# A change to a kernel

A Trainium2 kernel in raw Bass. Each change is traced through the code before it is run; then its result is given, and at the end why.

## The inputs

From the reference program:

~~~python
kernel_name = 'mk_xattn_ffn_d1_seqx_r2_7bd3d2'
~~~

The reference program's inputs, by name, type and shape:

~~~text
x: float32 [4, 1024, 1024]
ctx_2048: float32 [4, 1024, 1024]
mask_BxS2_ik0: int32 [4, 1024]
L0_xattn_Wq: float32 [1024, 1024]
L0_xattn_bq: float32 [1024]
L0_xattn_Wk: float32 [1024, 1024]
L0_xattn_bk: float32 [1024]
L0_xattn_Wv: float32 [1024, 1024]
L0_xattn_bv: float32 [1024]
L0_xattn_Wo: float32 [1024, 1024]
L0_xattn_bo: float32 [1024]
L0_xattn_ln_gamma: float32 [1024]
L0_xattn_ln_beta: float32 [1024]
L0_xattn_residual_scale: float32 []
L0_ffn_gate_weight: float32 [64, 1024]
L0_ffn_w_gate: float32 [64, 1024, 384]
L0_ffn_w_up: float32 [64, 1024, 384]
L0_ffn_w_down: float32 [64, 384, 1024]
~~~

## The kernel

This version passes the check below. Parts that the changes do not touch are left out, as marked.

~~~python
from contextlib import ExitStack
import math
import numpy as np
import concourse.bass as bass
from concourse import mybir
F32, F32R = mybir.dt.float32, mybir.dt.float32r
I32, U32 = mybir.dt.int32, mybir.dt.uint32
ALU, ACT, AX = mybir.AluOpType, mybir.ActivationFunctionType, mybir.AxisListType
P = 128
HD = 64
HALF = 512
TOPK = 8
W = 32
G = P // W
# ... lines 15 to 19 left out
class Scope:
# ... lines 21 to 23 left out
    def sb(self, name, shape, dt=F32):
        return self.stack.enter_context(self.nc.sbuf_tensor(f"{self.name}_{name}", shape, dt))
    def ps(self, name, shape, dt=F32):
        return self.stack.enter_context(self.nc.psum_tensor(f"{self.name}_ps_{name}", shape, dt))
    def sem(self, name):
        self.sems.append(self.nc.alloc_semaphore(f"{self.name}_{name}"))
        return self.sems[-1]
# ... lines 31 to 33 left out
def f32(ap):
    return ap.bitcast(F32)
def grouped(rows, s):
    n = rows.shape[1] // G
    return rows[:, s * n:(s + 1) * n, :].rearrange("o (j a) i -> a (o j) i", a=W)
def in_chunks(rows):
    return rows.rearrange("p (j s a) -> p j s a", s=G, a=W)
def by_quarter(rows):
# ... lines 42 to 53 stand in the diff
    STORES = (4, 1, 4)
    with ExitStack() as st:
        s = Scope(nc, st, "proj")
        w_raw = s.sb("w_raw", [P, PIECES, CP, HALF])
        w_hi, w_lo = s.sb("w_hi", [P, C, H], F32R), s.sb("w_lo", [P, C, H], F32R)
        a_raw = s.sb("a_raw", [P, C, HALF])
# ... lines 60 to 82 stand in the diff
        def blocks(eng, body):
            for p in (K, V, Q):
                body(p, 0, 0)
                with eng.Fori(0, NB // 2 - 1) as i:
                    body(p, i, 1)
                    body(p, i + 1, 0)
                body(p, NB // 2 - 1, 1)
        def is_first(t2, b):
            return known(t2) and b == 0
        def is_last(t2, b):
            return known(t2) and b == 1
        def following(p, t2, b):
            if is_last(t2, b):
                return (p + 1, 0, 0) if p < Q else None
            return (p, t2 + b, 1 - b)
# ... lines 98 to 104 stand in the diff
            m = piece(p, half, k)
            if m >= PIECES:
                eng.wait_ge(w_lo_done, m - PIECES + 1)
            rows = weights[p][k * CP * P:(k + 1) * CP * P, half * HALF:(half + 1) * HALF]
# ... lines 109 to 122 stand in the diff
            return slice(half * HALF, (half + 1) * HALF)
        with nc.Block() as block:
            @block.gpsimd
# ... lines 126 to 140 stand in the diff
                    load_weights(pool, K, 1, k)
                def body(p, t2, b):
                    after = following(p, t2, b)
                    if after is None:
# ... lines 145 to 151 stand in the diff
                            load_weights(pool, p + 1, 0, k)
                    if p < Q and is_last(t2, b):
                        for k in range(PIECES):
                            load_weights(pool, p + 1, 1, k)
                blocks(pool, body)
            @block.sync
            def _(sp):
                for k in range(PIECES):
                    load_weights(sp, K, 0, k)
                def load_x(j, jb):
                    sp.dma_start(xin[:, jb], x[bass.ds(j * P, P), :]).then_inc(x_in[jb], 16)
                load_x(0, 0)
# ... lines 164 to 170 stand in the diff
                        sp.dma_start(vst[bass.ds((2 * t2 + b) * HALF + r * P, P), h0:h0 + HALF // HD, :],
                                     f32(vo[:, q]).rearrange("p h two d -> p h (two d)")).then_inc(stored[q], 16)
                        return
                    cols = columns(b)
                    for hh in range(2):
                        bh = t2 * NH + 2 * g + hh
                        for k, tile in enumerate((o_hi, o_lo)):
                            if p == K:
                                dst = kst[bass.ds(bh, 1), k * HD:(k + 1) * HD, cols]
                            else:
# ... lines 181 to 202 stand in the diff
                    m = piece(p, half, k)
                    if m < PIECES:
                        act.wait_ge(w_first_in[k], 16)
                    else:
                        act.wait_ge(w_in[k], 16 * (m // PIECES))
# ... lines 208 to 221 stand in the diff
                    nc.scalar.activation(o_hi[:, q], acc[:, g % BANKS], ACT.Identity,
                                         bias=(bias_k if p == K else bias_q)[:, g:g + 1]).then_inc(o_hi_done, 1)
# ... lines 224 to 234 stand in the diff
                act.wait_ge(bias_in, 48)
                act.wait_ge(eps_ready, 1)
                def body(p, t2, b):
                    after = following(p, t2, b)
# ... lines 239 to 245 stand in the diff
                        if after and g < PIECES:
                            high(*after, g)
                        if is_last(t2, b) and after and g in (3, 4):
                            weights_high(p + 1, 0, 2 * (g - 3))
# ... lines 250 to 258 stand in the diff
                def weights_low(p, half, k):
                    dve.wait_ge(w_hi_done, piece(p, half, k) + 1)
                    where = (slice(None), chunks(k), columns(half))
# ... lines 262 to 271 stand in the diff
                        dve.wait_ge(o_hi_done, n + 1)
                        nc.vector.tensor_tensor(vo[:, q, :, 1], v32[:, q].rearrange("p (h d) -> p h d", d=HD),
                                                f32(vo[:, q, :, 0]), ALU.subtract).then_inc(o_lo_done, 1)
                        return
                    dve.wait_ge(o_hi_done, n + 1)
                    nc.vector.scalar_tensor_tensor(
                        out=o_lo[:, q], in0=acc[:, g % BANKS], scalar=(bias_k if p == K else bias_q)[:, g:g + 1], in1=f32(o_hi[:, q]),
                        op0=ALU.add, op1=ALU.subtract).then_inc(o_lo_done, 1)
                def layernorm(t2, b, g):
                    j, jb = norm_tile(t2, b, g), g // 2 % 2
                    dve.wait_ge(x_in[jb], 16 * (LN // 2 * (2 * t2 + b) + g // 4 + 1))
                    for h in range(HV):
                        nc.vector.bn_stats(stats[:, jb, h], xin[:, jb, columns(h)]).then_inc(stats_done, 1)
                    dve.wait_ge(stats_done, HV * (j + 1))
                    dve.sem_inc(dve_passed, 1)
                    nc.vector.bn_aggr(mv[:, jb], stats[:, jb]).then_inc(mv_done, 1)
                    dve.wait_ge(std_done, j + 1)
# ... lines 289 to 296 stand in the diff
                    low(K, 0, 0, k)
                    weights_low(K, 0, k)
                dve.wait_ge(bias_in, 48)
                def body(p, t2, b):
                    after = following(p, t2, b)
# ... lines 302 to 308 stand in the diff
                        if after and g < PIECES:
                            low(*after, g)
                        if is_last(t2, b) and after and g in (3, 4):
                            weights_low(p + 1, 0, 2 * (g - 3))
                            weights_low(p + 1, 0, 2 * (g - 3) + 1)
                        if p == K and g % 2 == 0:
                            layernorm(t2, b, g)
                blocks(dve, body)
            @block.tensor
# ... lines 318 to 326 stand in the diff
                                pe.wait_ge(a_lo_done, n * PIECES + c // CP + 1)
                            if is_first(t2, b) and r == 0 and c % CP == 0:
                                pe.wait_ge(w_lo_done, piece(p, half, c // CP) + 1)
                            if p == V:
                                hi, lo = (a[:, b, c, r * P:(r + 1) * P] for a in (a_hi, a_lo))
                                mhi, mlo = (w[:, c, columns(half)] for w in (w_hi, w_lo))
                            else:
                                hi, lo = (w[:, c, g * P:(g + 1) * P] for w in (w_hi, w_lo))
                                mhi, mlo = a_hi[:, b, c], a_lo[:, b, c]
                            o_ = acc[:, g % BANKS]
                            nc.tensor.matmul(o_, hi, mhi, start=(c == 0), stop=False)
# ... lines 338 to 353 stand in the diff
    NH, C, HV = NHB // B, S // P, S // HALF
    NPAIR = NHB // 2
    with ExitStack() as st:
# ... lines 357 to 363 left out
        H = NH * HD
# ... lines 365 to 376 left out
        stored = [s.sem(f"stored{i}") for i in range(2)]
        w_in, w_hi_done, w_lo_done = s.sem("w_in"), s.sem("w_hi_done"), s.sem("w_lo_done")
        sums_in, inverted, inverses_stored, first_in = s.sem("sums_in"), s.sem("inverted"), s.sem("inverses_stored"), s.sem("first_in")
        ctx_v = ctxst.rearrange("(c p) t -> p c t", p=P)
# ... lines 381 to 387 left out
        with nc.Block() as block:
            @block.sync
            def _(sp):
                sp.dma_start(m_int[:], mask).then_inc(mask_in, 16)
                def load_scores(i, bt, b):
                    bh = bt * NH + 2 * i + b
                    sp.dma_start(f32(kt[:, b]), kst[bass.ds(bh, 1)].rearrange("o p t -> (o p) t")).then_inc(kq_in[b], 16)
# ... lines 395 to 398 left out
                def load_values(i, bt, b):
                    for k in range(2):
                        src = vst_v[bt, :, :, bass.ds(2 * i + b, 1), k * HD:(k + 1) * HD]
# ... lines 402 to 431 left out
                for b in range(2):
                    sp.dma_start(x_t[:, b], x[b * P:(b + 1) * P, :]).then_inc(first_in, 16)
                    sp.dma_start(c_raw[:, b], ctx_v[:, :, b * P:(b + 1) * P]).then_inc(first_in, 16)
                    for k in range(2):
                        src = rsums[b].rearrange("(c k) n -> k c n", k=2)[k].partition_broadcast(HD)
# ... lines 437 to 464 left out
            def _(pe):
                def scores(pair, u):
# ... lines 467 to 472 left out
                    for h in range(HV):
                        cols = slice(h * HALF, (h + 1) * HALF)
                        nc.tensor.matmul(sc[:, u % 2, cols], kt[:, b, c * P:(c + 1) * P], qh[:, b, cols], start=True, stop=False)
                        last = nc.tensor.matmul(sc[:, u % 2, cols], kt[:, b, c * P:(c + 1) * P], ql[:, b, cols], start=False, stop=True)
                    last.then_inc(scores_done, 1)
                def values(pair, u, first):
# ... lines 479 to 484 left out
                    for h in range(HV):
# ... lines 486 to 488 left out
                        last = nc.tensor.matmul(o[:, b, cols], stationary(b, c, 1), p_hi[:, u % 2, cols], start=False, stop=(c == C - 1))
# ... lines 490 to 529 left out
            def _(dve):
# ... lines 531 to 543 left out
                for b in range(2):
                    z = (1 - b) * HD
                    nc.vector.memset(f32(v[:, b, :, z:z + HD]), float(np.float32(1.0 + 1e-8)))
                    last = nc.vector.memset(f32(v[:, b, :, z + 2 * HD:z + 3 * HD]), 0.0)
# ... lines 548 to 588 left out
def output_pass(nc, ctxst, sums, rsums, w_hi, w_lo, c_raw, r_t, x_t, bo, gamma, beta, rscale, x, gateT, acc, h2st, table, dir_sb, raw_first, w_first):
    H, T = ctxst.shape
    C, NT, E, HV = H // P, T // P, gateT.shape[1], H // HALF
    NCOL = 3
    n_at, base_at, last_at, row_at = directory(E)
    with ExitStack() as st:
# ... lines 595 to 605 left out
        rs_raw, rs_sb, eps = s.sb("rs_raw", [P, 1]), s.sb("rs", [P, 1]), s.sb("eps", [P, 1])
        ident, ones, before = s.sb("ident", [P, P]), s.sb("ones", [P, P]), s.sb("before", [P, P])
        ones_rows = s.sb("ones_rows", [P, P], F32R)
        stats, mv, std, rstd = s.sb("stats", [P, 2, HV, 6]), s.sb("mv", [P, 2, 2]), s.sb("std", [P, 2, 1]), s.sb("rstd", [P, 2, 1])
# ... lines 610 to 614 left out
        row_e, record = s.sb("row_e", [P, E]), s.sb("record", [P, 2, TOPK, 2])
        fill, zeros = s.sb("fill", [P, P, 2]), s.sb("zeros", [P, P])
        tile_id, cmp, started = s.sb("tile_id", [P, NCOL]), s.sb("cmp", [P, NCOL, E]), s.sb("started", [P, NCOL])
        first_of, row_f, row_i = s.sb("first_of", [P, NCOL]), s.sb("row_f", [P, NCOL]), s.sb("row_i", [P, NCOL], I32)
        cnt, tiles_i, tiles_f, upto, base = s.sb("cnt", [P, E]), s.sb("tiles_i", [P, E], I32), s.sb("tiles_f", [P, E]), s.sb("upto", [P, E]), s.sb("base", [P, E])
        o = s.ps("o", [P, 2, H])
        tps, lps, pps = s.ps("tps", [P, C, P]), s.ps("lps", [P, HALF]), s.ps("pps", [P, HALF])
        sums_in, inverted, inverses_stored = s.sem("sums_in"), s.sem("inverted"), s.sem("inverses_stored")
        c_in, x_in = [s.sem(f"c_in{i}") for i in range(2)], [s.sem(f"x_in{i}") for i in range(2)]
# ... lines 624 to 628 left out
        t_done, h2T_done, logits_done, diff_done, e8_done = s.sem("t_done"), s.sem("h2T_done"), s.sem("logits_done"), s.sem("diff_done"), s.sem("e8_done")
        route_step, mask_done, record_done, pos_done, slot_step, slot_done = s.sem("route_step"), s.sem("mask_done"), s.sem("record_done"), s.sem("pos_done"), s.sem("slot_step"), s.sem("slot_done")
        stored, scattered = [s.sem(f"stored{i}") for i in range(2)], [s.sem(f"scattered{i}") for i in range(2)]
# ... lines 632 to 635 left out
        ctx_v = ctxst.rearrange("(c p) t -> p c t", p=P)
# ... lines 637 to 640 left out
        def known(v):
            return isinstance(v, int)
# ... lines 643 to 656 left out
        with nc.Block() as block:
# ... lines 658 to 664 left out
                def load_x(i, b):
                    sp.dma_start(x_t[:, b], x[bass.ds(i * P, P), :]).then_inc(x_in[b], 16)
# ... lines 667 to 750 left out
            def _(pe):
# ... lines 752 to 766 left out
                def transpose(j, b):
                    pe.wait_ge(h2_done, j + 1)
                    for c in range(C):
                        last = nc.tensor.transpose(tps[:, c], h2[:, b, c * P:(c + 1) * P], ident[:])
                    last.then_inc(t_done, 1)
                def logits_of(j):
# ... lines 773 to 777 left out
                    for c in range(C):
                        last = nc.tensor.matmul(lps[:, 0:E], h2T[:, c], gate_sb[:, c], start=(c == 0), stop=(c == C - 1))
# ... lines 780 to 983 left out
def experts_pass(nc, h2st, hst, table, dir_sb, raw_first, w_gate, w_up, w_down, acc):
    E, H, I = w_gate.shape
    C, CI, HV = H // P, I // P, H // HALF
    n_at, base_at, last_at, row_at = directory(E)
    NDIR = dir_sb.shape[1]
    MAX_TILES = NDIR - row_at - 1
    with ExitStack() as st:
        s = Scope(nc, st, "moe")
        raw_g, raw_u = raw_first
        raw_d = s.sb("raw_d", [P, CI, H])
        gu_hi, gu_lo = s.sb("gu_hi", [P, 2, 2, C, I], F32R), s.sb("gu_lo", [P, 2, 2, C, I], F32R)
# ... lines 995 to 999 left out
        rec_g, rec_w, rec_s = s.sb("rec_g", [P, G, 2]), s.sb("rec_w", [P, 2]), s.sb("rec_s", [P, 2])
        group, rows = s.sb("group", [P, 1]), s.sb("rows", [P, G], I32)
        hidden_g = s.sb("hidden_g", [P, G, I // G])
        gate_ps, up_ps, hT_ps = s.ps("gate", [P, HALF]), s.ps("up", [P, HALF]), s.ps("hT", [P, G * P])
        turned, y_ps = s.ps("turned", [P, H]), s.ps("y", [P, H])
# ... lines 1005 to 1010 left out
        raw_in = [s.sem(f"raw_in{i}") for i in range(3)]
        ready, zeroed, pool_passed, sp_passed = s.sem("ready"), s.sem("zeroed"), s.sem("pool_passed"), s.sem("sp_passed")
        rows_done, turned_done, hidden_stored, hidden_in = s.sem("rows_done"), s.sem("turned_done"), s.sem("hidden_stored"), s.sem("hidden_in")
        act_passed = s.sem("act_passed")
        w_hi_done, w_lo_done = s.sem("w_hi_done"), s.sem("w_lo_done")
        rec_g_in, rec_w_in, rec_s_in, gathered, added = s.sem("rec_g_in"), s.sem("rec_w_in"), s.sem("rec_s_in"), s.sem("gathered"), s.sem("added")
        xT_hi_done, xT_lo_done = s.sem("xT_hi_done"), s.sem("xT_lo_done")
# ... lines 1018 to 1031 stand in the diff
                body(1, 1, True, True)
            with eng.Fori(1 if peel else 0, E // 2 - 1) as h:
                body(2 * h, 0, True, True)
                body(2 * h + 1, 1, True, True)
            body(E - 2, 0, True, False)
            body(E - 1, 1, False, False)
        def expert_tiles(eng, e, first_tile, tile):
            n = eng.value_load(dir_sb[0:1, bass.ds(n_at + e, 1)], min_val=1, max_val=REGION // P)
            base = eng.value_load(dir_sb[0:1, bass.ds(base_at + e, 1)], min_val=0, max_val=MAX_TILES - 64)
            first_tile(base)
            with eng.If(n > 1):
                with eng.Fori(1, n) as j:
                    tile(base + j)
        with nc.Block() as block:
            @block.sync
            def _(sp):
                def record_groups(rows):
                    for k in range(G):
                        sp.dma_start(rec_g[k * W:(k + 1) * W], rows.rearrange("(g b) w -> b g w", b=W)).then_inc(rec_g_in, 16)
                record_groups(table[REGION:REGION + P, :])
                sp.dma_start(rec_w[:], table[REGION:REGION + P, :]).then_inc(rec_w_in, 16)
                for loaded in raw_in[:2]:
                    sp.sem_inc(loaded, 16)
                sp.sem_inc(hidden_stored, 16)
                sp.sem_inc(hidden_in, 16 * G)
                for k in range(G):
                    sp.dma_start(raw_d[k * W:(k + 1) * W], grouped(w_down[0:1], k)).then_inc(raw_in[2], 16)
                last_tile = sp.value_load(dir_sb[0:1, last_at:last_at + 1], min_val=E - 1, max_val=MAX_TILES - 2)
# ... lines 1060 to 1062 left out
                def record(dst, t, sem):
                    sp.dma_start(dst[:], record_rows(t)).then_inc(sem, 16)
                for t in range(3):
                    sp.wait_ge(rows_done, t + 1)
                    record_groups(record_rows(t + 1))
                def tile(t, is_first=False):
                    sp.wait_ge(hidden_done, t + 2)
                    sp.wait_ge(hidden_in, 16 * G * (t + 1))
# ... lines 1071 to 1086 stand in the diff
                def expert(e, b, has_next, has_second):
                    expert_tiles(sp, e, lambda t: tile(t, isinstance(e, int) and e == 0), tile)
                experts(sp, expert, peel=True)
                sp.wait_ge(added, 16 * last_tile + 16)
                record(rec_s, last_tile, rec_s_in)
                sp.wait_ge(rec_w_in, 16 * last_tile + 32)
                sp.sem_inc(sp_passed, 1)
                sp.wait_ge(rec_g_in, 16 * G * last_tile + 5 * 16 * G)
                sp.sem_inc(sp_passed, 1)
                sp.wait_ge(gathered, 16 * G * last_tile + 4 * 16 * G)
                sp.sem_inc(sp_passed, 1)
                sp.wait_ge(added, 16 * last_tile + 32)
                sp.sem_inc(sp_passed, 1)
            @block.gpsimd
            def _(pool):
                last_tile = pool.value_load(dir_sb[0:1, last_at:last_at + 1], min_val=E - 1, max_val=MAX_TILES - 2)
                def gather(t):
                    pool.wait_ge(rec_g_in, 16 * G * (t + 1))
                    pool.wait_ge(turned_done, t)
                    pool.sem_inc(pool_passed, 1)
                    nc.gpsimd.tensor_scalar(rows[:], rec_g[:].bitcast(I32)[:, :, 0], float(G), group[:], ALU.mult, ALU.add).then_inc(rows_done, 1)
                    pool.wait_ge(rows_done, t + 1)
                    pool.sem_inc(pool_passed, 1)
                    for g in range(G):
                        nc.gpsimd.indirect_dma_start(
                            out=tokens[:, g * (H // G):(g + 1) * (H // G)], out_offset=None, in_=h2_quarters,
                            in_offset=bass.IndirectOffsetOnAxis(ap=rows[:, g:g + 1], axis=0)).then_inc(gathered, 16)
                def add(t):
                    pool.wait_ge(rec_s_in, 16 * (t + 2))
                    pool.sem_inc(pool_passed, 1)
                    pool.wait_ge(y_done, t + 3)
                    pool.sem_inc(pool_passed, 1)
                    nc.gpsimd.indirect_dma_start(
                        out=acc[:, :], out_offset=bass.IndirectOffsetOnAxis(ap=rec_s[:].bitcast(I32)[:, 0:1], axis=0),
                        in_=y[:], in_offset=None, compute_op=ALU.add).then_inc(added, 16)
                pool.wait_ge(ready, G)
                gather(0)
                nc.gpsimd.memset(f32(d_lo[:, 1]), 0.0).then_inc(zeroed, 1)
# ... lines 1125 to 1132 stand in the diff
                def down(t, b):
                    pe.wait_ge(hT_lo_done, t + 2)
                    pe.wait_ge(y_done, t + 2)
                    for h in range(HV):
                        cols = slice(h * HALF, (h + 1) * HALF)
                        for c in range(CI):
                            nc.tensor.matmul(y_ps[:, cols], hT_hi[:, c], d_hi[:, b, c, cols], start=(c == 0), stop=False)
                            nc.tensor.matmul(y_ps[:, cols], hT_hi[:, c], d_lo[:, b, c, cols], start=False, stop=False)
                            last = nc.tensor.matmul(y_ps[:, cols], hT_lo[:, c], d_hi[:, b, c, cols], start=False, stop=(c == CI - 1))
                    last.then_inc(down_done, 1)
                def tile(t, b, b_before, e=None):
                    pe.wait_ge(xT_lo_done, t + 1)
# ... lines 1145 to 1152 stand in the diff
                        last.then_inc(gu_done, 1)
                    down(t - 1, b_before)
                    if e is not None:
                        pe.wait_ge(w_lo_done, PIECES * e + PIECES)
                pe.wait_ge(zeroed, 3)
                def expert(e, b, has_next, has_second):
# ... lines 1159 to 1164 stand in the diff
                def split(e, b, lo, hi):
                    for n, (raw, loaded, high, low) in enumerate(pieces(b)):
                        if lo <= n < hi:
                            act.wait_ge(loaded, (16 * G if loaded is raw_in[2] else 16) * (e + 1))
                            nc.scalar.copy(high, raw).then_inc(w_hi_done, 1)
                def tokens_high(t):
                    act.wait_ge(turned_done, t + 1)
                    if not (isinstance(t, int) and t == 0):
                        act.wait_ge(gu_done, 2 * t)
                    nc.scalar.copy(by_group(xT_hi), xT_ps).then_inc(xT_hi_done, 1)
                def output(t, is_first=False):
                    act.wait_ge(down_done, t + 2)
# ... lines 1177 to 1215 stand in the diff
                last_tile = act.value_load(dir_sb[0:1, last_at:last_at + 1], min_val=E - 1, max_val=MAX_TILES - 2)
                output(last_tile)
            @block.vector
            def _(dve):
                def split(e, b, lo, hi):
                    for n, (raw, loaded, high, low) in enumerate(pieces(b)):
                        if lo <= n < hi:
                            dve.wait_ge(w_hi_done, PIECES * e + n + 1)
                            nc.vector.tensor_tensor(low, raw, f32(high), ALU.subtract).then_inc(w_lo_done, 1)
# ... lines 1225 to 1227 left out
                def turn_tokens(t):
# ... lines 1229 to 1231 left out
                    nc.vector.transpose(turned[:], tokens[:]).then_inc(turned_done, 1)
# ... lines 1233 to 1236 left out
                def tile(t, e=None, b=None):
                    dve.wait_ge(silu_done, t + 1)
                    dve.wait_ge(gu_done, 2 * t + 2)
                    dve.wait_ge(hidden_stored, 16 * (t + 1))
                    dve.wait_ge(rec_w_in, 16 * (t + 1))
# ... lines 1242 to 1255 stand in the diff
                for k in range(G):
                    nc.vector.memset(group[k * W:(k + 1) * W], float(k)).then_inc(ready, 1)
# ... lines 1258 to 1267 stand in the diff
                        expert_tiles(dve, e, lambda t: tile(t, e + 1, 1 - b), tile)
                        split(e + 1, 1 - b, GU, PIECES)
                    else:
                        expert_tiles(dve, e, tile, tile)
                experts(dve, expert)
def cross_attention_and_experts(nc, x, ctxT, mask, wqT, bq, wkT, bk, wvT, bv, woT, bo, gamma, beta, rscale,
                                gateT, w_gate, w_up, w_down, out):
    H, T = ctxT.shape
    B, E = mask.shape[1], w_gate.shape[0]
# ... lines 1277 to 1288 stand in the diff
        raw_first = [raw[:, k * (H // P) * I:(k + 1) * (H // P) * I].rearrange("p (c i) -> p c i", i=I) for k in range(2)]
        dir_sb = first.sb("dir", [1, directory(E)[-1] + 1 + 3 * P], I32)
        with ExitStack() as st:
            ahead = Scope(nc, st, "ahead")
# ... lines 1293 to 1298 left out
def kernel(**inputs):
# ... lines 1300 to 1303 left out
    B, S, H = x.shape
    T = B * S
    def transposed(name):
        return given[name].reshape(-1, H).T
# ... lines 1308 to 1333 left out
~~~

## The check

Each version is built for the chip and then run in the instruction-level simulator with its race detector on. The run must end, and the outputs must be finite and agree with the reference within bounds. A version can fail by a data race, a semaphore race, a deadlock, NaN or inf, wrong values, a read of memory that it has not written, or a refusal by the build. The simulator fills memory that was never written with NaN and refuses most reads of bytes that still belong to an earlier tile.

## Change 1, to the kernel above

~~~diff
--- before.py
+++ after.py
@@ -42,12 +42,13 @@
     return rows.rearrange("p (s j a) -> p j s a", s=G, a=W)
 def row_broadcast(dram_row, n):
     return dram_row.broadcast_to([P, n])
-def projections_pass(nc, ctxT, x, wkT, wvT, wqT, bk, bv, bq, xnT, kst, vst, qst):
+def projections_pass(nc, ctxT, x, wkT, wvT, wqT, bk, bv, bq, xnst, kst, vst, qst):
     H, T = ctxT.shape
     C = H // P
     NB = T // HALF
     NH = H // HD
-    G, BANKS, PIECES, LN = C, 4, 4, HALF // P
+    ROUNDS, BANKS, PIECES, LN = C, 4, 4, HALF // P
+    GROUPS = HALF // W
     CP = C // PIECES
     HV = H // HALF
     K, V, Q = range(3)
@@ -60,23 +61,24 @@
         a_hi, a_lo = s.sb("a_hi", [P, 2, C, HALF], F32R), s.sb("a_lo", [P, 2, C, HALF], F32R)
         o, v32 = s.sb("o", [P, 2, 2 * HALF], F32R), s.sb("v32", [P, 2, HALF])
         bias_k, bias_q, bias_v = s.sb("bias_k", [P, C]), s.sb("bias_q", [P, C]), s.sb("bias_v", [P, H])
-        xin, xn, xT = s.sb("xin", [P, 2, H]), s.sb("xn", [P, 2, H]), s.sb("xT", [P, 2, C, P])
+        rows = s.sb("rows", [P, 4, H])
+        xin, xn = rows[:, 0:2], rows[:, 2:4]
+        xg = rows[:].rearrange("p q n -> p (q n)").rearrange("p (g n) -> p g n", g=GROUPS)
         stats, mv = s.sb("stats", [P, 2, HV, 6]), s.sb("mv", [P, 2, 2])
-        std, rstd, eps, ident = s.sb("std", [P, 2, 1]), s.sb("rstd", [P, 2, 1]), s.sb("eps", [P, 1]), s.sb("ident", [P, P])
-        acc, tps = s.ps("acc", [P, BANKS, HALF]), s.ps("tps", [P, 2, C, P])
+        std, rstd, eps = s.sb("std", [P, 2, 1]), s.sb("rstd", [P, 2, 1]), s.sb("eps", [P, 1])
+        acc = s.ps("acc", [P, BANKS, HALF])
         o_hi, o_lo = o[:, :, 0:HALF], o[:, :, HALF:2 * HALF]
         vo = o[:].rearrange("p q (h two d) -> p q h two d", two=2, d=HD)
         w_first_in, w_in, a_in = [s.sem(f"w_first_in{k}") for k in range(PIECES)], [s.sem(f"w_in{k}") for k in range(PIECES)], [s.sem(f"a_in{k}") for k in range(PIECES)]
-        x_in, xT_stored = [s.sem(f"x_in{b}") for b in range(2)], [s.sem(f"xT_stored{b}") for b in range(2)]
-        bias_in, eps_ready, zeroed, ident_ready = s.sem("bias_in"), s.sem("eps_ready"), s.sem("zeroed"), s.sem("ident_ready")
+        x_in, xn_stored = [s.sem(f"x_in{b}") for b in range(2)], [s.sem(f"xn_stored{b}") for b in range(2)]
+        bias_in, eps_ready, xg_in = s.sem("bias_in"), s.sem("eps_ready"), s.sem("xg_in")
         w_hi_done, w_lo_done, a_hi_done, a_lo_done = s.sem("w_hi_done"), s.sem("w_lo_done"), s.sem("a_hi_done"), s.sem("a_lo_done")
         stats_done, mv_done, std_done, rstd_done = s.sem("stats_done"), s.sem("mv_done"), s.sem("std_done"), s.sem("rstd_done")
-        xn_done, t_done, xT_done = s.sem("xn_done"), s.sem("t_done"), s.sem("xT_done")
+        xn_done, turned_done = s.sem("xn_done"), s.sem("turned_done")
         product_done, v32_done, o_hi_done, o_lo_done = s.sem("product_done"), s.sem("v32_done"), s.sem("o_hi_done"), s.sem("o_lo_done")
         stored = [s.sem(f"stored{q}") for q in range(2)]
         dve_passed, sp_passed = s.sem("dve_passed"), s.sem("sp_passed")
-        sources = [src.rearrange("(c p) t -> p c t", p=P) for src in (ctxT, ctxT, xnT)]
-        xnT_v = sources[Q]
+        ctx_v = ctxT.rearrange("(c p) t -> p c t", p=P)
         weights = (wkT, wvT, wqT)
         def known(v):
             return isinstance(v, int)
@@ -98,7 +100,7 @@
         def number(p, t2, b):
             return p * NB + 2 * t2 + b
         def stores_before(p, t2, b, g):
-            return 16 * (sum(STORES[i] * NB * G // 2 for i in range(p)) + STORES[p] * ((2 * t2 + b) * (G // 2) + g // 2))
+            return 16 * (sum(STORES[i] * NB * ROUNDS // 2 for i in range(p)) + STORES[p] * ((2 * t2 + b) * (ROUNDS // 2) + g // 2))
         def piece(p, half, k):
             return (2 * p + half) * PIECES + k
         def load_weights(eng, p, half, k):
@@ -109,14 +111,16 @@
             eng.dma_start(w_raw[:, k], rows.rearrange("(c p) n -> p c n", p=P)).then_inc(w_in[k] if m >= PIECES else w_first_in[k], 16)
         def norm_tile(t2, b, g):
             return LN * (2 * t2 + b) + g // 2 if g % 2 == 0 else None
-        def transposed_tile(p, t2, b, g):
-            if g % 2 == 0 or p == Q or p == V and not (is_first(t2, b) and g == 1) or p == K and is_first(t2, b) and g == 1:
-                return None
-            if p == V:
-                return LN * NB - 1
-            return LN * (2 * t2 + b) + (g - 3) // 2
-        def stored_tiles(p, t2, b, g):
-            return LN // 2 * (NB if p == V else 2 * t2 + b) + (g - 3) // 2 // 2
+        def turned(p, k):
+            raw = a_raw[:, chunks(k)]
+            if p < Q:
+                return raw
+            return raw.rearrange("p c t -> p (c t)").rearrange("p (g c b) -> p c g b", g=GROUPS, b=W)
+        def split(p, tile, b, k):
+            piece = tile[:, b, chunks(k)]
+            if p < Q:
+                return piece
+            return piece.rearrange("p c (g b) -> p c g b", b=W)
         def chunks(k):
             return slice(k * CP, (k + 1) * CP)
         def columns(half):
@@ -126,15 +130,18 @@
             def _(pool):
                 def load(p, t2, b):
                     n, t = number(p, t2, b), 2 * t2 + b
+                    if p == Q:
+                        if not is_first(t2, b):
+                            pool.wait_ge(turned_done, PIECES * t)
+                        for k in range(P // W):
+                            part = xnst[bass.ds(t * HALF, HALF), k * (H * W // P):(k + 1) * (H * W // P)]
+                            pool.dma_start(xg[k * W:(k + 1) * W], part.rearrange("(g b) n -> b g n", b=W)).then_inc(xg_in, 16)
+                        return
                     for k in range(PIECES):
                         if not (known(n) and n == 0):
                             pool.wait_ge(a_lo_done, (n - 1) * PIECES + k + 1)
-                        pool.dma_start(a_raw[:, chunks(k)], sources[p][:, chunks(k), bass.ds(t * HALF, HALF)]).then_inc(a_in[k], 16)
+                        pool.dma_start(a_raw[:, chunks(k)], ctx_v[:, chunks(k), bass.ds(t * HALF, HALF)]).then_inc(a_in[k], 16)
                 load(K, 0, 0)
-                nc.gpsimd.memset(ident[:], 0.0).then_inc(zeroed, 1)
-                pool.wait_ge(zeroed, 1)
-                nc.gpsimd.affine_select(out=ident[:], in_=ident[:], compare_op=ALU.not_equal, fill=1.0, base=0,
-                                        pattern=[[-1, P]], channel_multiplier=1).then_inc(ident_ready, 1)
                 for dst, src in ((bias_k, bk), (bias_q, bq), (bias_v, row_broadcast(bv, H))):
                     pool.dma_start(dst[:], src).then_inc(bias_in, 16)
                 for k in range(PIECES):
@@ -145,7 +152,7 @@
                         return
                     if p == V and is_last(t2, b):
                         for j in range(2):
-                            pool.wait_ge(xT_stored[j], 16 * LN * NB // 2)
+                            pool.wait_ge(xn_stored[j], 16 * LN * NB // 2)
                     load(*after)
                     if p < Q and is_first(t2, b):
                         for k in range(PIECES):
@@ -164,7 +171,7 @@
                 load_x(1, 1)
                 def store(p, t2, b, g):
                     n, q = number(p, t2, b), g % 2
-                    sp.wait_ge(o_lo_done, n * G + g + 1)
+                    sp.wait_ge(o_lo_done, n * ROUNDS + g + 1)
                     if p == V:
                         half, r = g // LN, g % LN
                         h0 = half * (HALF // HD)
@@ -181,22 +188,18 @@
                                 dst = qst[bass.ds(bh, 1), k, :, cols]
                             sp.dma_start(dst.rearrange("o d t -> (o d) t"), f32(tile[hh * HD:(hh + 1) * HD, q])).then_inc(stored[q], 16)
                 def body(p, t2, b):
-                    for g in range(G):
+                    for g in range(ROUNDS):
                         store(p, t2, b, g)
-                        if p == K and g % 2 == 0 and not (is_last(t2, b) and g // 2 + 2 >= LN):
-                            j = norm_tile(t2, b, g)
+                        if p == K and g % 2 == 0:
+                            j, jb = norm_tile(t2, b, g), g // 2 % 2
                             sp.wait_ge(xn_done, j + 1)
                             sp.sem_inc(sp_passed, 1)
-                            load_x(j + 2, g // 2 % 2)
-                        j = transposed_tile(p, t2, b, g)
-                        if j is not None:
-                            jb = (g - 3) // 2 % 2
-                            sp.wait_ge(xT_done, j + 1)
-                            sp.sem_inc(sp_passed, 1)
-                            sp.dma_start(xnT_v[:, :, bass.ds(j * P, P)], xT[:, jb]).then_inc(xT_stored[jb], 16)
+                            sp.dma_start(xnst[bass.ds(j * P, P), :], xn[:, jb]).then_inc(xn_stored[jb], 16)
+                            if not (is_last(t2, b) and g // 2 + 2 >= LN):
+                                load_x(j + 2, jb)
                 blocks(sp, body)
                 for q in range(2):
-                    sp.wait_ge(stored[q], 16 * sum(STORES) * NB * G // 2)
+                    sp.wait_ge(stored[q], 16 * sum(STORES) * NB * ROUNDS // 2)
             @block.scalar
             def _(act):
                 def weights_high(p, half, k):
@@ -208,14 +211,17 @@
                     nc.scalar.copy(w_hi[:, chunks(k), columns(half)], w_raw[:, k]).then_inc(w_hi_done, 1)
                 def high(p, t2, b, k):
                     n = number(p, t2, b)
-                    act.wait_ge(a_in[k], 16 * (n + 1))
-                    nc.scalar.copy(a_hi[:, b, chunks(k)], a_raw[:, chunks(k)]).then_inc(a_hi_done, 1)
+                    if p < Q:
+                        act.wait_ge(a_in[k], 16 * (n + 1))
+                    else:
+                        act.wait_ge(turned_done, (2 * t2 + b) * PIECES + k + 1)
+                    nc.scalar.copy(split(p, a_hi, b, k), turned(p, k)).then_inc(a_hi_done, 1)
                 def evacuate(p, t2, b, g):
-                    n, q = number(p, t2, b) * G + g, g % 2
+                    n, q = number(p, t2, b) * ROUNDS + g, g % 2
                     if not (p == K and is_first(t2, b) and g < 2):
                         act.wait_ge(stored[q], stores_before(p, t2, b, g))
                     if p == V:
-                        act.wait_ge(v32_done, (2 * t2 + b) * G + g + 1)
+                        act.wait_ge(v32_done, (2 * t2 + b) * ROUNDS + g + 1)
                         nc.scalar.copy(vo[:, q, :, 0], v32[:, q].rearrange("p (h d) -> p h d", d=HD)).then_inc(o_hi_done, 1)
                         return
                     act.wait_ge(product_done, n + 1)
@@ -224,11 +230,6 @@
                 def root(j, jb):
                     act.wait_ge(mv_done, j + 1)
                     nc.scalar.activation(std[:, jb], mv[:, jb, 1:2], ACT.Sqrt, bias=eps[:]).then_inc(std_done, 1)
-                def transposed(j, jb, tiles_before):
-                    act.wait_ge(t_done, j + 1)
-                    if not (known(tiles_before) and tiles_before == 0):
-                        act.wait_ge(xT_stored[jb], 16 * tiles_before)
-                    nc.scalar.copy(xT[:, jb], tps[:, jb]).then_inc(xT_done, 1)
                 for k in range(PIECES):
                     high(K, 0, 0, k)
                     weights_high(K, 0, k)
@@ -239,7 +240,7 @@
                     if is_first(t2, b):
                         weights_high(p, 1, 0)
                         weights_high(p, 1, 1)
-                    for g in range(G):
+                    for g in range(ROUNDS):
                         evacuate(p, t2, b, g)
                         if is_first(t2, b) and g < 2:
                             weights_high(p, 1, 2 + g)
@@ -250,9 +251,6 @@
                             weights_high(p + 1, 0, 2 * (g - 3) + 1)
                         if p == K and g % 2 == 0:
                             root(norm_tile(t2, b, g), g // 2 % 2)
-                        j = transposed_tile(p, t2, b, g)
-                        if j is not None:
-                            transposed(j, (g - 3) // 2 % 2, stored_tiles(p, t2, b, g))
                 blocks(act, body)
             @block.vector
             def _(dve):
@@ -262,10 +260,16 @@
                     nc.vector.tensor_tensor(w_lo[where], w_raw[:, k], f32(w_hi[where]), ALU.subtract).then_inc(w_lo_done, 1)
                 def low(p, t2, b, k):
                     dve.wait_ge(a_hi_done, number(p, t2, b) * PIECES + k + 1)
-                    nc.vector.tensor_tensor(a_lo[:, b, chunks(k)], a_raw[:, chunks(k)], f32(a_hi[:, b, chunks(k)]),
+                    nc.vector.tensor_tensor(split(p, a_lo, b, k), turned(p, k), f32(split(p, a_hi, b, k)),
                                             ALU.subtract).then_inc(a_lo_done, 1)
+                def turn(p, t2, b, k):
+                    n = number(p, t2, b)
+                    dve.wait_ge(xg_in, 16 * (P // W) * (2 * t2 + b + 1))
+                    dve.wait_ge(a_lo_done, (n - 1) * PIECES + k + 1)
+                    columns_of_piece = slice(k * CP * W, (k + 1) * CP * W)
+                    nc.vector.transpose(a_raw[:, chunks(k)].rearrange("p c t -> p (c t)"), xg[:, :, columns_of_piece]).then_inc(turned_done, 1)
                 def evacuate(p, t2, b, g):
-                    n, q = number(p, t2, b) * G + g, g % 2
+                    n, q = number(p, t2, b) * ROUNDS + g, g % 2
                     if p == V:
                         dve.wait_ge(product_done, n + 1)
                         nc.vector.tensor_tensor(v32[:, q], acc[:, g % BANKS], bias_v[:, columns(g // LN)], ALU.add).then_inc(v32_done, 1)
@@ -289,8 +293,8 @@
                     nc.vector.reciprocal(rstd[:, jb], std[:, jb]).then_inc(rstd_done, 1)
                     dve.wait_ge(rstd_done, j + 1)
                     if not (is_first(t2, b) and g < 4):
-                        dve.wait_ge(t_done, j - 1)
-                    nc.vector.tensor_scalar(xn[:, jb], xin[:, jb], mv[:, jb, 0:1], rstd[:, jb],
+                        dve.wait_ge(xn_stored[jb], 16 * (LN // 2 * (2 * t2 + b) + g // 4))
+                    nc.vector.tensor_scalar(by_quarter(xn[:, jb]), in_chunks(xin[:, jb]), mv[:, jb, 0:1], rstd[:, jb],
                                             ALU.subtract, ALU.mult).then_inc(xn_done, 1)
                 nc.vector.memset(eps[:], EPS).then_inc(eps_ready, 1)
                 for k in range(PIECES):
@@ -302,7 +306,9 @@
                     if is_first(t2, b):
                         weights_low(p, 1, 0)
                         weights_low(p, 1, 1)
-                    for g in range(G):
+                    for g in range(ROUNDS):
+                        if after and after[0] == Q and g < PIECES:
+                            turn(*after, g)
                         evacuate(p, t2, b, g)
                         if is_first(t2, b) and g < 2:
                             weights_low(p, 1, 2 + g)
@@ -318,9 +324,9 @@
             def _(pe):
                 def body(p, t2, b):
                     n = number(p, t2, b)
-                    for g in range(G):
+                    for g in range(ROUNDS):
                         if not (p == K and is_first(t2, b) and g < BANKS):
-                            pe.wait_ge(o_lo_done, n * G + g - BANKS + 1)
+                            pe.wait_ge(o_lo_done, n * ROUNDS + g - BANKS + 1)
                         half, r = g // LN, g % LN
                         for c in range(C):
                             if g == 0 and c % CP == 0:
@@ -338,16 +344,6 @@
                             nc.tensor.matmul(o_, hi, mlo, start=False, stop=False)
                             last = nc.tensor.matmul(o_, lo, mhi, start=False, stop=(c == C - 1))
                         last.then_inc(product_done, 1)
-                        j = transposed_tile(p, t2, b, g)
-                        if j is not None:
-                            jb = (g - 3) // 2 % 2
-                            pe.wait_ge(xn_done, j + 1)
-                            if not (p == K and is_first(t2, b) and g < 7):
-                                pe.wait_ge(xT_done, j - 1)
-                            for c in range(C):
-                                last = nc.tensor.transpose(tps[:, jb, c], xn[:, jb, c * P:(c + 1) * P], ident[:])
-                            last.then_inc(t_done, 1)
-                pe.wait_ge(ident_ready, 1)
                 blocks(pe, body)
 def attention_pass(nc, kst, qst, vst, mask, ctxst, sums, rsums, B, S, woT, w_first, wo_hi, wo_lo, x, c_raw, r_t, x_t):
     NHB = kst.shape[0]
@@ -1018,14 +1014,15 @@
         gu_done, silu_done, hidden_done = s.sem("gu_done"), s.sem("silu_done"), s.sem("hidden_done")
         hT_done, hT_hi_done, hT_lo_done = s.sem("hT_done"), s.sem("hT_hi_done"), s.sem("hT_lo_done")
         down_done, y_done = s.sem("down_done"), s.sem("y_done")
+        CHUNKS = C // 2
+        GU = 2 * C // CHUNKS
+        PIECES = GU + CI
         def pieces(b):
             for k, raw in enumerate((raw_g, raw_u)):
-                for c in range(0, C, 2):
-                    yield raw[:, c:c + 2], raw_in[k], gu_hi[:, b, k, c:c + 2], gu_lo[:, b, k, c:c + 2]
+                for c in range(0, C, CHUNKS):
+                    yield raw[:, c:c + CHUNKS], raw_in[k], gu_hi[:, b, k, c:c + CHUNKS], gu_lo[:, b, k, c:c + CHUNKS]
             for c in range(CI):
                 yield raw_d[:, c], raw_in[2], d_hi[:, b, c], d_lo[:, b, c]
-        GU = C
-        PIECES = GU + CI
         def experts(eng, body, peel=False):
             if peel:
                 body(0, 0, True, True)
@@ -1071,16 +1068,16 @@
                     sp.sem_inc(sp_passed, 1)
                     sp.dma_start(hst[:, :], hidden[:]).then_inc(hidden_stored, 16)
                     record(rec_w, t + 1, rec_w_in)
-                    if not is_first:
-                        sp.wait_ge(added, 16 * t)
-                    sp.sem_inc(sp_passed, 1)
-                    record(rec_s, t - 1, rec_s_in)
                     sp.wait_ge(hidden_stored, 16 * (t + 2))
                     sp.wait_ge(hT_done, t + 1)
                     sp.sem_inc(sp_passed, 1)
                     for k in range(G):
                         part = hst[:, k * (I // G):(k + 1) * (I // G)].rearrange("(g b) n -> b g n", b=W)
                         sp.dma_start(hidden_g[k * W:(k + 1) * W], part).then_inc(hidden_in, 16)
+                    if not is_first:
+                        sp.wait_ge(added, 16 * t)
+                    sp.sem_inc(sp_passed, 1)
+                    record(rec_s, t - 1, rec_s_in)
                     sp.wait_ge(rows_done, t + 4)
                     sp.sem_inc(sp_passed, 1)
                     record_groups(record_rows(t + 4))
@@ -1125,8 +1122,8 @@
                 gather(1)
                 gather(2)
                 with pool.Fori(0, last_tile + 1) as t:
+                    add(t - 1)
                     gather(t + 3)
-                    add(t - 1)
                 add(last_tile)
             @block.tensor
             def _(pe):
@@ -1145,8 +1142,8 @@
                     pe.wait_ge(hidden_done, t + 1)
                     for k, o in enumerate((gate_ps, up_ps)):
                         for c in range(C):
-                            if e is not None and c % 2 == 0:
-                                pe.wait_ge(w_lo_done, PIECES * e + k * (C // 2) + c // 2 + 1)
+                            if e is not None and c % CHUNKS == 0:
+                                pe.wait_ge(w_lo_done, PIECES * e + (k * C + c) // CHUNKS + 1)
                             nc.tensor.matmul(o[:, 0:I], xT_hi[:, c], gu_hi[:, b, k, c], start=(c == 0), stop=False)
                             nc.tensor.matmul(o[:, 0:I], xT_hi[:, c], gu_lo[:, b, k, c], start=False, stop=False)
                             last = nc.tensor.matmul(o[:, 0:I], xT_lo[:, c], gu_hi[:, b, k, c], start=False, stop=(c == C - 1))
@@ -1159,6 +1156,8 @@
                     expert_tiles(pe, e, lambda t: tile(t, b, 1 - b, e), lambda t: tile(t, b, b))
                 experts(pe, expert)
                 last_tile = pe.value_load(dir_sb[0:1, last_at:last_at + 1], min_val=E - 1, max_val=MAX_TILES - 2)
+                pe.wait_ge(hidden_done, last_tile + 2)
+                pe.sem_inc(gu_done, 1)
                 down(last_tile, (E - 1) % 2)
             @block.scalar
             def _(act):
@@ -1177,39 +1176,50 @@
                     if not is_first:
                         act.wait_ge(added, 16 * (t + 1))
                     nc.scalar.copy(y[:], y_ps[:]).then_inc(y_done, 1)
-                def load_gate_up(e):
-                    act.wait_ge(w_lo_done, PIECES * (e - 1) + GU)
-                    for k, (raw, src) in enumerate(((raw_g, w_gate), (raw_u, w_up))):
-                        act.dma_start(raw[:], src[bass.ds(e, 1)].rearrange("o (c p) i -> p (o c) i", p=P)).then_inc(raw_in[k], 16)
+                def load_gate_up(e, k):
+                    act.wait_ge(w_lo_done, PIECES * (e - 1) + (k + 1) * GU // 2)
+                    raw, src = ((raw_g, w_gate), (raw_u, w_up))[k]
+                    act.dma_start(raw[:], src[bass.ds(e, 1)].rearrange("o (c p) i -> p (o c) i", p=P)).then_inc(raw_in[k], 16)
                 def load_down(e):
                     act.wait_ge(w_lo_done, PIECES * (e - 1) + PIECES)
                     act.sem_inc(act_passed, 1)
                     for s in range(G):
                         act.dma_start(raw_d[s * W:(s + 1) * W], grouped(w_down[bass.ds(e, 1)], s)).then_inc(raw_in[2], 16)
-                def tile(t, e=None, b=None, more=False, is_first=False):
+                def gated(t):
                     act.wait_ge(gu_done, 2 * t + 1)
                     act.wait_ge(hidden_done, t + 1)
                     nc.scalar.activation(silu[:], gate_ps[:, 0:I], ACT.Silu).then_inc(silu_done, 1)
-                    tokens_high(t + 1)
-                    if e is not None:
-                        split(e, b, 0, GU)
-                    output(t - 1, is_first)
+                def turned_high(t):
                     act.wait_ge(hT_done, t + 2)
                     nc.scalar.copy(by_group(hT_hi), hT_v).then_inc(hT_hi_done, 1)
+                def tile(t):
+                    tokens_high(t + 1)
+                    output(t - 1)
+                    turned_high(t)
+                    gated(t + 1)
+                def first_tile(t, e, b, more, is_first):
+                    tokens_high(t + 1)
+                    load_down(e)
+                    split(e, b, 0, 2)
+                    output(t - 1, is_first)
+                    split(e, b, 2, 3)
+                    turned_high(t)
+                    split(e, b, 3, GU)
+                    gated(t + 1)
                     if more:
-                        load_gate_up(e + 1)
+                        load_gate_up(e + 1, 0)
+                        load_gate_up(e + 1, 1)
                 act.sem_inc(y_done, 1)
-                split(0, 0, 0, C // 2)
+                split(0, 0, 0, GU // 2)
                 tokens_high(0)
-                split(0, 0, C // 2, PIECES)
-                load_gate_up(1)
-                load_down(1)
+                split(0, 0, GU // 2, PIECES)
+                load_gate_up(1, 0)
+                load_gate_up(1, 1)
+                gated(0)
                 def expert(e, b, has_next, has_second):
                     if has_next:
-                        expert_tiles(act, e, lambda t: tile(t, e + 1, 1 - b, has_second, isinstance(e, int) and e == 0), tile)
+                        expert_tiles(act, e, lambda t: first_tile(t, e + 1, 1 - b, has_second, isinstance(e, int) and e == 0), tile)
                         split(e + 1, 1 - b, GU, PIECES)
-                        if has_second:
-                            load_down(e + 2)
                     else:
                         expert_tiles(act, e, tile, tile)
                 experts(act, expert, peel=True)
@@ -1242,14 +1252,18 @@
                     nc.vector.scalar_tensor_tensor(out=hidden[:], in0=silu[:], scalar=rec_w[:, 1:2], in1=up_ps[:, 0:I],
                                                    op0=ALU.mult, op1=ALU.mult).then_inc(hidden_done, 1)
                     tokens_low(t + 1)
+                    if e is not None:
+                        split(e, b, 0, 1)
                     turn_tokens(t + 2)
                     if e is not None:
-                        split(e, b, 0, GU // 2)
+                        split(e, b, 1, 2)
                     turn_hidden(t)
                     if e is not None:
-                        split(e, b, GU // 2, GU)
+                        split(e, b, 2, 3)
                     dve.wait_ge(hT_hi_done, t + 1)
                     nc.vector.tensor_tensor(by_group(hT_lo), hT_v, f32(by_group(hT_hi)), ALU.subtract).then_inc(hT_lo_done, 1)
+                    if e is not None:
+                        split(e, b, 3, GU)
                 dve.sem_inc(hidden_done, 1)
                 dve.sem_inc(hT_lo_done, 1)
                 dve.sem_inc(hT_done, 1)
@@ -1258,10 +1272,10 @@
                 nc.vector.memset(f32(d_hi[:, 1]), 0.0).then_inc(zeroed, 1)
                 nc.vector.memset(f32(hT_hi[:]), 0.0)
                 nc.vector.memset(f32(hT_lo[:]), 0.0).then_inc(zeroed, 1)
-                split(0, 0, 0, C // 2)
+                split(0, 0, 0, GU // 2)
                 turn_tokens(0)
                 tokens_low(0)
-                split(0, 0, C // 2, PIECES)
+                split(0, 0, GU // 2, PIECES)
                 turn_tokens(1)
                 def expert(e, b, has_next, has_second):
                     if has_next:
@@ -1277,12 +1291,12 @@
     S, NH = T // B, H // HD
     def scratch(name, shape, dt=F32):
         return nc.dram_tensor(name, shape, dt, kind="Internal").ap()
-    xnT = scratch("xnT", (H, T))
+    xnst = scratch("xnst", (T, H))
     kst, qst, vst = scratch("kst", (B * NH, 2 * HD, S)), scratch("qst", (B * NH, 2, HD, S)), scratch("vst", (T, NH, 2 * HD))
     ctxst, sums, rsums = scratch("ctxst", (H, T)), scratch("sums", (T // P, NH, P)), scratch("rsums", (T // P, NH, P))
     h2st, hst, table = scratch("h2st", (T + P, H)), scratch("hst", (P, w_gate.shape[2])), scratch("table", (table_regions(E) * REGION, 2))
     I = w_gate.shape[2]
-    projections_pass(nc, ctxT, x, wkT, wvT, wqT, bk, bv, bq, xnT, kst, vst, qst)
+    projections_pass(nc, ctxT, x, wkT, wvT, wqT, bk, bv, bq, xnst, kst, vst, qst)
     with ExitStack() as first_st:
         first = Scope(nc, first_st, "first")
         raw = first.sb("raw", [P, 2 * H // P * I])
~~~

### Trace

**Step 1, hunks in order.**
- Projections header: local `G` becomes `ROUNDS`, `GROUPS = HALF // W` appears, scratch `xnT` becomes `xnst`.
- Buffers: `rows` [P,4,H] holds `xin`, `xn` and the alias `xg`. `xT`, `ident`, PSUM `tps` and their semaphores go. `xn_stored`, `xg_in`, `turned_done` come.
- `turned` and `split` views replace `transposed_tile` and `stored_tiles`.
- Pool: Q blocks load `xg` from `xnst`; the identity is gone.
- SP: stores `xn` rows and reloads `x`.
- ACT: `high` waits on `turned_done` for Q.
- DVE: new `turn`; the `xn` write is permuted.
- PE: transposes removed.
- Experts: `CHUNKS`, `GU`, `PIECES`. SP's `rec_s` load moves later; pool's `add` moves before `gather`; PE has new waits and a final `gu_done` increment. ACT is reordered into `gated`, `turned_high`, `first_tile`. The DVE splits are spread out.
- Top level: `xnst` has shape (T, H).

**Step 2, sizes.** `g in (3, 4)` with C rounds and `half = g // LN` point to H=1024, C=8, CP=2. `rows` is 4·1024 floats, the same as the old `xin` plus `xn`, and `xT` and `ident` disappear, so SBUF shrinks. The view `xg` is [128, 16, 256], and H·W/P = 256 agrees.

**Step 3, do the data land right?** `by_quarter(xn)` puts feature j·128+s·32+a at column s·256+j·32+a. Pool part k goes to partitions 32k.., so xg[32k+b, g, 32j+a] is token 32g+b, feature 128j+32k+a. `turn` for piece k takes columns 64k..64k+63, that is j=2k and 2k+1. Each 32x32 block m = 2g+c is transposed in place: out[32k'+a, 64g+32c+b]. `turned` reads "(g c b)" with g=16, b=32, c=2, and `split` writes c, (g b). Token 32g+b lands at column 32g+b, chunk 2k+c. The values are right. The transpose has a [128,16,64] input and a [128,1024] output, both 1024 elements. Whether the builder wants equal shapes the Trainium skill does not say; this stays a small risk. The dtype is fp32 on both sides and both lie in SBUF.

The widest operands have three free dims. `s3s3d3_tt` is three 3-D patterns, and the elementwise operands are one partition dim plus three, so they fit if the partition is counted apart.

**Step 4, can `xn` be overwritten early?** Layernorm at block B, round g waits `xn_stored[jb]` at 16·(2B + g//4). B=0, g=4: 16, and tile 0's store is the only earlier one of parity 0. B=1, g=0: 32, with tiles 0 and 2 stored. B=1, g=6: 48, with tiles 1, 3, 5. The counts are exact. A later store needs `xn_done`, which follows that wait, so two stores never share a semaphore in flight. SP issues `load_x(j + 2, jb)` after `xn_done`, when `xin[jb]` has been read.

**Step 5, does `xg` overwrite live rows?** Pool waits both `xn_stored[j]` at 16·LN·NB//2, all 2·NB stores each. Every store follows its `xn_done`, hence the last read of `xin`. That also orders the DRAM read of `xnst` after its writes. For Q block t≥1 pool waits `turned_done` 4t, the four turns of block t-1. DVE waits `xg_in` 64·(t+1), with four DMAs per block and no next group in flight before all turns, so only the full sum can meet it.

**Step 6, `a_raw` between DVE and ACT.** `turn` waits `a_lo_done` (n-1)·4+k+1. For Q block 0 this is the last V block's `low`, which had waited `a_hi_done`, which had waited `a_in`. So the old DMA write and both reads are over. ACT's `high` waits `turned_done` 4t+k+1, and DVE's `low` waits `a_hi_done` after it. `turn(*after, g)` stands before `evacuate`, and its inputs need neither this evacuation nor a later one: no cycle. In the last V block g=0 it needs pool's load, which needs only K-phase stores.

The targets `a_hi[:, 1-b]` are still filled after `evacuate`, whose product wait means block n-1's matmuls are finished.

**Step 7, removed PE and identity code.** `ident_ready`, `t_done`, `xT_done` have no remaining waits in the shown projection code, whose lines are all printed. No PSUM reader of `tps` remains.

**Step 8, expert pieces.** CHUNKS=4, GU=4. PE waits 7e+1, +2, +3, +4 with CI=3, at (k,c)=(0,0),(0,4),(1,0),(1,4), matching the order `pieces` yields. `load_gate_up(e,0)` waits +2 and (e,1) waits +4 of the previous expert: exactly the low parts of each raw buffer. Gate loads: 1 in the preamble, then e+2 from expert e with `has_second`. Down loads: e+1 from each expert with `has_next`, so 1..E-1, each once. Each waits `PIECES*(e-1)+PIECES`, done in the preamble for e=1 and at the end of an earlier expert for the others.

**Step 9, weight buffers reused.** `first_tile` begins with `tokens_high(t+1)`, waiting `gu_done` 2(t+1): the other parity's gate and up matmuls are complete before `split(e,b,0,2)`. The down parts are written after `output(t-1)` has seen `down_done` t+1, so `down(t-1, b_before)` is complete.

**Step 10, gate pipeline.** `gated(0)` waits `gu_done` 1 and `hidden_done` 1, the latter preset. In tile t, `gated(t+1)` waits `gu_done` 2t+3 and `hidden_done` t+2. PE's gate for t+1 waits `xT_lo_done` t+2, given by `tokens_low(t+1)` in DVE tile t, and the next expert's first gate pieces, split earlier in the same first tile. DVE's hidden(t) needs `silu_done` t+1, already produced. It moves. At the end `gated(last+1)` wants 2·last+3: the matmuls give 2·last+2 and PE's `sem_inc(gu_done, 1)` gives one more. PE first waits `hidden_done` last+2, after DVE's `gu_done` wait, so no wait is met early. `gate_ps` holds old written values and its silu is unused.

PE overwrites `gate_ps` for t+1 only after hidden(t), which followed silu(t). `turned_high` follows `output(t-1)`, so `hT_hi` is not being read by `down(t-1)`.

**Step 11, DVE/ACT interleave.** ACT emits pieces 0,1, then output, piece 2, turned_high, piece 3. DVE consumes 0, turn_tokens, 1, turn_hidden, 2, hT_lo, 3. Piece 2 needs only output(t-1), fed by `hT_lo_done` from tile t-1; `turned_high(t)` needs turn_hidden(t), which precedes DVE's piece 2. There is no crossing.

**Step 12, pool and SP order.** Iteration t: `add(t-1)` wants `rec_s_in` 16(t+1) and `y_done` t+2, from SP tile t and ACT's output(t-1). SP reaches the record after `hidden_stored` 16(t+2) and `hT_done` t+1, both independent of add(t-1) and gather(t+3). Then `gather(t+3)` gives `rows_done` t+4, which SP awaits next. t=0: add(-1) has its record with no `added` wait. Output(t-1) needs `added` 16t, adds -1..t-2, from the previous iteration. After the loop SP waits 16·last+16, met by add(last-1). `gather(t+3)` needs `turned_done` t+3 from DVE tile t, whose tokens(t+2) were gathered one iteration before. The helpers `turn_tokens` and `turn_hidden` have left-out waits; their bodies are not altered.

**Step 13, weighing.** Every traced count closes. The riskiest new access is pool's DMA into `xg` over `xin` and `xn`, closed by `pool.wait_ge(xn_stored[j], 16 * LN * NB // 2)`. The remaining doubt is the builder's view of the transpose's unequal ranks. The forecast is that the version passes.

Verdict before the run: it passes the check (chance of passing: 85 in 100).

### Result

The version passed the check. It also gave the right result on a Trainium2 chip.

## Why change 1 passed

A near version failed with a semaphore race:

~~~text
SemaphoreRace: PE (I-17347) increments semaphore 121:moe_gu_done from 572 to 573 and is not ordered after Activation (I-18039)'s wait for it >= 571, which can be met by PE (I-17290) (incremented it to 571) and also by this update: on hardware the wait may pass after either.
~~~

From that version to this one:

~~~diff
--- before.py
+++ after.py
@@ -1157,4 +1157,5 @@
                 experts(pe, expert)
                 last_tile = pe.value_load(dir_sb[0:1, last_at:last_at + 1], min_val=E - 1, max_val=MAX_TILES - 2)
+                pe.wait_ge(hidden_done, last_tile + 2)
                 pe.sem_inc(gu_done, 1)
                 down(last_tile, (E - 1) % 2)
~~~

The weak point is the closing `pe.sem_inc(gu_done, 1)`. It exists because ACT now ends with `gated(last+1)`, which waits `gu_done` at 2·last+3. The message's step from 572 to 573 gives last = 285, so its wait for 571 = 2·285+1 is the one in `gated(285)`.

The near version lacks `pe.wait_ge(hidden_done, last_tile + 2)`. Nothing then puts the bare increment after ACT's wait or after the increments that this wait counts, so the wait can be met by the gate matmul or by the increment. The PSUM page says that a sequencer instruction waits only for dispatch of earlier engine work, not for its completion. Silu could then read `gate_ps` too early; harm on a chip is possible, but the near version is not shown run on one.

The added wait closes this. `hidden_done` starts at 1, and DVE's last hidden write brings it to 287. That write follows `dve.wait_ge(silu_done, t + 1)`, hence ACT's wait for 571, and `dve.wait_ge(gu_done, 2 * t + 2)`, hence 572. The increment therefore comes after both matmul updates. The message names only the order after the wait; the rule applied is: an increment that a `>=` wait does not count but that could meet it must be ordered after that wait or after the increments that the wait counted. The page supplies the hardware reason.

The trace in hindsight. Step 10 decided it: it found the bare increment, counted 2·last+3, and named the `hidden_done` wait that holds it back. It cited DVE's `gu_done` wait for the order; the path through ACT's wait also runs over `silu_done`.

Step 11 is false in "Piece 2 needs only output(t-1)": ACT's `split` also has `act.wait_ge(loaded, ...)`, here `raw_in[1]` at 16(e+1). That load was issued earlier, so no cycle follows.

Step 2 inferred H=1024, and step 12 rested on left-out waits of `turn_tokens` and `turn_hidden`. The pass, with the chip's right result, settles step 3's doubt over the transpose's unequal ranks. The trace ranked the `xg` alias as riskiest; the near version failed at the `gu_done` increment.

To carry over. When a software-pipelined loop gets a bare semaphore increment to release its extra last wait, check for every earlier wait it could meet that the increment is ordered after that wait, or after completion of the engine instructions whose increments that wait counted.
